# A change to a kernel

A Trainium2 kernel in Tile. Each change is traced through the code before it is run; then its result is given, and at the end why.

## The inputs

The reference program's inputs, by name, type and shape:

~~~text
x: float32 [16, 256, 256]
ctx_1024: float32 [16, 120, 256]
g_xattn: float32 [1]
g_ffn: float32 [1]
L0_xattn_pe: float32 [512, 64]
L0_xattn_W_in: float32 [256, 256]
L0_xattn_b_in: float32 [256]
L0_xattn_g_ln: float32 [256]
L0_xattn_beta_ln: float32 [256]
L0_xattn_Wp1: float32 [64, 320]
L0_xattn_bp1: float32 [320]
L0_xattn_Wp2: float32 [320, 256]
L0_xattn_bp2: float32 [256]
L0_xattn_a: float32 [1]
L0_xattn_g1: float32 [256]
L0_xattn_be1: float32 [256]
L0_xattn_W1a: float32 [256, 512]
L0_xattn_b1a: float32 [512]
L0_xattn_W1b: float32 [512, 256]
L0_xattn_b1b: float32 [256]
L0_xattn_g2: float32 [256]
L0_xattn_be2: float32 [256]
L0_xattn_W2a: float32 [256, 512]
L0_xattn_b2a: float32 [512]
L0_xattn_W2b: float32 [512, 256]
L0_xattn_b2b: float32 [256]
L0_ffn_Wm: float32 [256, 256]
L0_ffn_bm: float32 [256]
L0_ffn_expert_emb: float32 [32, 16]
L0_ffn_W1: float32 [16, 32, 128]
L0_ffn_b1: float32 [16, 128]
L0_ffn_W2: float32 [16, 128, 32]
L0_ffn_b2: float32 [16, 32]
L0_ffn_Wo: float32 [256, 256]
L0_ffn_bo: float32 [256]
~~~

## The kernel

This version passes the check below. Parts that the changes do not touch are left out, as marked.

~~~python
from contextlib import ExitStack
from functools import partial
from itertools import chain
import concourse.bass as bass
import concourse.tile as tile
from concourse import mybir
from concourse.masks import make_identity
from concourse._compat import with_exitstack
FP = mybir.dt.float32
FR = mybir.dt.float32r
I32 = mybir.dt.int32
AF = mybir.ActivationFunctionType
ALU = mybir.AluOpType
AX = mybir.AxisListType
PSUM = bass.MemoryType.PSUM
DRAM = bass.MemoryType.DRAM
P = 128
B, L, D = 16, 256, 256
S = 120
SH = S // 2
SQ = SH // 2
LF = 512
DPOS = 64
DP1 = DPOS + D
DFF = 2 * D
NM = DFF // P
H, HD, E, I = 8, 32, 16, 128
NT = B * L // P
NB = 8
TB = 512
EPS = 1e-5
PW = 320
CH = 8
NK = P // CH
KST = 3 * HD + 2
GE = 2
AHEAD = 2
COPIES = 4
LOG2E = 1.4426950408889634
MAGIC = 1.5 * 2**23 + 127
EXP2 = (-0.00132646, 0.00967162, -0.05550735, 0.2402224, -0.69314698)
GUESS = 0.703952253
CUBIC = 0.375 ** 0.5
NH = 3
WIN = L + SQ
N1 = 4
XB = 5
FINISH = 8 * 3 * D
ROUTE = 12 * TB + 6 * TB
MLP = 24 * TB + 12 * NM * D
IDLE = 2 * TB
PARTS = 1, 1, 1
HALVES = ("turn", "first", "turn", "first"), ("conv", "second", "conv", "second")
PREPARE = 20
LAG = 2
LOAD = E + 2
LASTS = 20, 20
SWITCH = 16, 16
COLS, at = {}, 0
# ... lines 60 to 65 left out
NCOL = at
ROWS_Z = {n: i * D for i, n in enumerate(("b_in", "g_ln", "beta_ln"))}
ROWS = {n: i * D for i, n in enumerate(("b1b", "b2b", "bo"))}
NROW = 3 * D
# ... lines 70 to 73 left out
):
    nc = tc.nc
    dram = ctx.enter_context(tc.tile_pool(name="dram", bufs=1, space=DRAM))
    base = ctx.enter_context(tc.tile_pool(name="base", bufs=1))
    const = ctx.enter_context(tc.tile_pool(name="const", bufs=1))
    small = ctx.enter_context(tc.tile_pool(name="small", bufs=2))
    x_tiles = x.rearrange("(t p) d -> p t d", p=P)
    out_tiles = out.rearrange("(t p) d -> p t d", p=P)
    cv = const.tile([P, NCOL], FP, name="cv")
    ident = const.tile([P, P], FP, name="ident")
    rev = const.tile([P, E], FP, name="rev")
    Y = const.tile([P, NT, D], FP, name="Y")
    mv1 = const.tile([P, NT, 2], FP, name="mv1")
    mv2 = const.tile([P, NT, 2], FP, name="mv2")
    mv3 = const.tile([P, NT, 2], FP, name="mv3")
    def col(name, i=0, n=P):
        c = COLS[name] + i
        return cv[0:n, c : c + 1]
    def scalar(name, func):
        t = const.tile([P, 1], FP, name=f"s_{name}")
        nc.scalar.activation(t, col(name), func)
        return t
    def split(hi, lo, src, scale, eng=None):
        eng = eng or nc.vector
        eng.tensor_scalar(hi, src, scale, None, ALU.mult)
        nc.vector.scalar_tensor_tensor(lo, src, scale, hi.bitcast(FP), ALU.mult, ALU.subtract)
    def rsqrt_eps(*args, **kwargs):
        gen = rsqrt_some(*args, **kwargs)
        try:
            while True:
                next(gen)
        except StopIteration as e:
            return e.value
    def rsqrt_some(name, v, n, parts=P, twice=False, pool=small, bufs=2):
        m = 2 * n if twice else n
        ve, r, t = (
            pool.tile([P, m], FP, name=f"{name}_{k}", tag=f"{name}_{k}", bufs=bufs)[0:parts]
# ... lines 111 to 131 left out
    def stats(mv, i, src, parts=P):
        st = small.tile([P, 6], FP, name="bn", tag="bn", bufs=4)[0:parts]
        nc.vector.bn_stats(st, src)
        nc.vector.bn_aggr(mv[0:parts, i, :], st)
    def offset(mean, r, n):
        off = small.tile([P, n], FP, name="off", tag=f"off{n}", bufs=4 if n == 4 else 2)
        nc.vector.scalar_tensor_tensor(off, mean, -1.0, r, ALU.mult, ALU.mult)
        return off
    def normed(dst, src, mv, t0, r, off=None):
        mean = mv[:, t0 : t0 + 4, 0]
        for j in range(4):
            c = slice(j, j + 1)
            if off is not None:
                nc.scalar.activation(
                    dst[:, j, :], src[:, j, :], AF.Identity, bias=off[:, c], scale=r[:, c]
                )
            else:
                nc.vector.tensor_scalar(
                    dst[:, j, :], src[:, j, :], mean[:, c], r[:, c], ALU.subtract, ALU.mult
                )
    def parted(dst, src, row, n):
        for j in range(0, 4, 4 // n):
            k = slice(j, j + 4 // n)
            nc.gpsimd.tensor_tensor(
                dst[:, k, :], src[:, k, :], row.unsqueeze(1).to_broadcast([P, 4 // n, D]), ALU.add
            )
    def three(out, pairs):
        n = len(pairs)
        for i, ((l_hi, l_lo), (r_hi, r_lo)) in enumerate(pairs):
            for j, (l, r) in enumerate(((l_hi, r_hi), (l_hi, r_lo), (l_lo, r_hi))):
                nc.tensor.matmul(
                    out=out, lhsT=l, rhs=r, start=(i == 0 and j == 0),
                    stop=(i == n - 1 and j == 2),
                )
    def shift_through(ps, w, be, b, dst):
        for m in range(NM):
            for k in range(2):
                nc.tensor.matmul(
                    out=ps[:, m : m + 1], lhsT=w[:, k, bass.ts(m, P)], rhs=col(be, k),
                    start=(k == 0), stop=(k == 1),
                )
            yield
        c = COLS[b]
        nc.vector.tensor_tensor(dst, ps[:, 0:NM], cv[:, c : c + NM], ALU.add)
    def pair(pool, name, shape, bufs=1):
        return tuple(
            pool.tile(shape, FR, name=f"{name}_{k}", tag=f"{name}_{k}", bufs=bufs)
            for k in ("hi", "lo")
        )
    def turn(job, bank, place=None):
        job.nt = place or pair(base, "nt", [P, 2, TB])
        for k in range(2):
            ps = bank("turn")
            for j in range(4):
                nc.tensor.transpose(ps[:, bass.ts(j, P)], job.n[:, j, bass.ts(k, P)], ident)
            hi, lo = (t[:, k] for t in job.nt)
            nc.scalar.copy(hi, ps)
            nc.vector.tensor_tensor(lo, ps, hi.bitcast(FP), ALU.subtract)
            yield 4 * P
    def project(ps, job, w, m):
        hi, lo = job.nt
        c = bass.ts(m, P)
        three(ps, [((w[0][:, k, c], w[1][:, k, c]), (hi[:, k], lo[:, k])) for k in range(2)])
    def first(job, bank, w, b, bh, by_table):
        job.s = []
        for m in range(NM):
            ps = bank("first")
            project(ps, job, w, m)
            if job.room:
                hi, lo, f = job.room(m)
            else:
                hi, lo = pair(s_in[0], "s", [P, TB], s_in[1])
                f = base.tile([P, TB], FP, name="silu", tag="silu", bufs=2)
            job.s.append((hi, lo))
            if by_table:
                nc.scalar.activation(hi, ps, AF.Silu, bias=b[:, m : m + 1])
                nc.scalar.activation(f, ps, AF.Silu, bias=b[:, m : m + 1])
            else:
                nc.scalar.activation(f, ps, AF.Tanh, bias=bh[:, m : m + 1], scale=0.5)
                nc.vector.tensor_scalar(f, f, 0.5, 0.5, ALU.mult, ALU.add)
                nc.vector.scalar_tensor_tensor(f, ps, b[:, m : m + 1], f, ALU.add, ALU.mult)
                nc.vector.tensor_copy(hi, f)
            eng = nc.vector if by_table and (m >= NM // 2 or job.by_vector) else nc.gpsimd
            eng.tensor_tensor(lo, f, hi.bitcast(FP), ALU.subtract)
            yield 6 * TB
    def second(job, bank, v, done, wide, bias=None):
        s = job.s
        def part(ps, j2, j, k, halves, whole):
            c = bass.ts(2 * j2 + j, P)
            for i, (l, r) in halves:
                nc.tensor.matmul(
                    out=ps[:, j, :], lhsT=s[k][l][:, c], rhs=v[r][:, k],
                    start=(k == 0 and i == 0 and not (whole and (j or bias))),
                    stop=(k == NM - 1 and i == 2 and not (whole and not j)),
                )
        halves = tuple(enumerate(((0, 0), (0, 1), (1, 0))))
        def two():
            return bank("second").rearrange("p (j d) -> p j d", j=2)
        if wide:
            both = [two(), two()]
            if bias:
                for ps in both:
                    nc.tensor.matmul(
                        out=ps, lhsT=bias[0], rhs=bias[1].unsqueeze(1).to_broadcast([2 * HD, 2, D]),
                        start=True, stop=False,
                    )
            for k in range(NM):
                for h in (halves[:2], halves[2:]):
                    for j in range(4):
                        part(both[j // 2], j // 2, j % 2, k, h, True)
                if k < NM - 1:
                    yield
            for j2 in range(2):
                done(j2, both[j2])
            yield
            return
        for j2 in range(2):
            ps = two()
            for j in range(2):
                for k in range(NM):
                    part(ps, j2, j, k, halves, False)
                if j == 0:
                    yield 3 * NM * D
            done(j2, ps)
            yield 3 * NM * D
    class Mlp2:
        def __init__(self, i, room=None):
            self.i, self.room, self.by_vector = i, room, False
        def stats(self):
            for t in range(4 * self.i, 4 * self.i + 4):
                stats(mv2, t, Y[:, t, :])
        def norms(self, *more):
            t0, jobs = 4 * self.i, (self, *more)
            n = 4 * len(jobs)
            r = rsqrt_eps(f"r2{n}", mv2[:, t0 : t0 + n, 1], n)
            for k, job in enumerate(jobs):
                job.r = r[:, 4 * k : 4 * k + 4]
        def load(self):
            t0 = 4 * self.i
            self.x = base.tile([P, 4, D], FP, name="xr", tag="xr")
            nc.sync.dma_start(self.x, x_tiles[:, t0 : t0 + 4, :])
        def prep(self, pool=base, name="n"):
            t0 = 4 * self.i
            self.n = pool.tile([P, 4, D], FP, name=name, tag=name)
            off = offset(mv2[:, t0 : t0 + 4, 0], self.r, 4) if self.i else None
            normed(self.n, Y[:, t0 : t0 + 4, :], mv2, t0, self.r, off)
        def stream(self):
            t0 = 4 * self.i
            nc.vector.scalar_tensor_tensor(
                self.x, Y[:, t0 : t0 + 4, :], tgx, self.x, ALU.mult, ALU.add
            )
            parted(self.x, self.x, tb2b, PARTS[0])
        def first(self, bank):
            return first(self, bank, w2, b2f, b2h, self.i < 2)
        def second(self, bank):
            t0 = 4 * self.i
            def done(j2, ps):
                y = Y[:, t0 + 2 * j2 : t0 + 2 * j2 + 2, :]
                nc.vector.scalar_tensor_tensor(
                    y, ps, tgx, self.x[:, 2 * j2 : 2 * j2 + 2, :], ALU.mult, ALU.add
                )
                for j in (t0 + 2 * j2, t0 + 2 * j2 + 1):
                    stats(mv3, j, Y[:, j, :])
            return second(self, bank, v2, done, self.i < 2)
# ... lines 296 to 310 left out
    NG = 4 * H
    grp = [P, NG, E]
    g_d = {}
    class Route:
        def __init__(self, i):
            self.i = i
        def norms(self):
            t0 = 4 * self.i
            self.r = rsqrt_eps("r3", mv3[:, t0 : t0 + 4, 1], 4)
        def prep(self):
            t0 = 4 * self.i
            y = Y[:, t0 : t0 + 4, :]
            self.n = base.tile([P, 4, D], FP, name="n", tag="n")
            off = offset(mv3[:, t0 : t0 + 4, 0], self.r, 4) if self.i else None
            normed(self.n, y, mv3, t0, self.r, off)
        def shift(self):
            y = Y[:, 4 * self.i : 4 * self.i + 4, :]
            parted(y, y, tbo, PARTS[2])
        def first(self, bank):
            self.t = pair(route, "t", [P, 2, TB])
            self.td = dram.tile([2, 2, P, TB], FP, name="t_d", tag="t_d", bufs=2)
            for q in range(2):
                hi, lo = (t[:, q] for t in self.t)
                ps = bank("first")
                project(ps, self, wm, q)
                nc.scalar.activation(hi, ps, AF.Identity, bias=col("bm", q))
                nc.vector.scalar_tensor_tensor(
                    lo, ps, col("bm", q), hi.bitcast(FP), ALU.add, ALU.subtract
                )
                for k, t in enumerate((hi, lo)):
                    nc.sync.dma_start(self.td[q, k], t.bitcast(FP))
                yield 6 * TB
        def second(self, bank):
            ps = bank("second")
            pairs = [((bd[0][:, q], bd[1][:, q]), tuple(t[:, q] for t in self.t)) for q in range(2)]
            three(ps, pairs)
            yield from self.choose(ps)
        def choose(self, ps):
            lg = route.tile([P, TB], FP, name="gt", tag="gt")
            nc.vector.transpose(lg, ps)
            lg = lg.rearrange("p (g e) -> p g e", e=E)
            def t3(name):
                return route.tile(grp, FP, name=name, tag=name)
            def t2(name):
                return small.tile([P, NG], FP, name=name, tag=name, bufs=1)
            def wide(t):
                return t.unsqueeze(2).to_broadcast(grp)
# ... lines 358 to 394 left out
            gt = route.tile([P, TB], FP, name="gt", tag="gt")
            nc.vector.transpose(gt, self.ex.rearrange("p g e -> p (g e)"))
            yield
            gd = dram.tile([H, COPIES, E, TB], FP, name="g_d", tag="g_d", bufs=2)
            for k in range(COPIES):
                nc.sync.dma_start(gd[:, k], gt)
            g_d[self.i] = gd
    def some(gen, n=1):
        for _ in range(n):
            next(gen, None)
    def fetch_gates(n, t):
        per = 2 * E // GE
        i, q, e = n // per, n % per // (E // GE), n % (E // GE) * GE
        src = bass.AP(
            tensor=g_d[i].tensor, offset=g_d[i].offset + (4 * q * COPIES * E + e) * TB,
            ap=[[E * TB, 4 * COPIES], [0, HD // COPIES], [1, GE * TB]],
        )
        nc.sync.dma_start(t.rearrange("p e t -> p (e t)"), src)
    def load_stacks(i, td):
        for q in range(2):
            t = stacks[(2 * i + q) % 3]
            for part, k in enumerate((0, 1, 0)):
                nc.sync.dma_start(
                    t[bass.ts(part, HD)].bitcast(FP), td[q, k].rearrange("(h r) t -> r h t", r=HD)
                )
    def lay_some(job, j):
        v = job.lay.rearrange("p j d -> p (j d)").rearrange("p (b j t) -> p b j t", j=4, t=HD)
        for k in range(j, j + 2):
            nc.vector.transpose(v[:, :, k, :], job.n[:, k, :])
    def lay_down(job):
        job.laid = dram.tile([2 * P, TB], FP, name="laid_d", tag="laid_d", bufs=4)
        for a in range(4):
            nc.sync.dma_start(
                job.laid.rearrange("(b i) (a c) -> a i b c", i=HD, a=4)[a],
                job.lay[bass.ts(a, HD)]
                .rearrange("p j d -> p (j d)")
                .rearrange("p (b c) -> p b c", c=P),
            )
    def fetch(job):
        t = base.tile([P, 4, D], FP, name="n", tag="n")
        job.turned = t.rearrange("p j d -> p (j d)").rearrange("p (k c) -> p k c", k=2)
        nc.sync.dma_start(job.turned, job.laid.rearrange("(k f) c -> f k c", k=2))
    with ExitStack() as ph:
        banks = {
            name: ph.enter_context(tc.tile_pool(name=f"b_{name}", bufs=2, space=PSUM))
            for name in ("turn", "first", "second", "conv")
        }
        def bank(name):
            return banks[name].tile([P, TB], FP, name=f"b_{name}", tag=f"b_{name}")
        first_p = ph.enter_context(tc.tile_pool(name="first_p", bufs=1, side="right"))
        early = ph.enter_context(tc.tile_pool(name="early", bufs=2, side="right"))
        s_in = early, NM + 2
        cst = ph.enter_context(ExitStack())
        conv_p = cst.enter_context(tc.tile_pool(name="conv_p", bufs=1, side="right"))
        front_st = ph.enter_context(ExitStack())
        front = front_st.enter_context(tc.tile_pool(name="front", bufs=1))
        zn = conv_p.tile([P, P // 2, 2, 3 * B], FP, name="zn")
        w1 = tuple(first_p.tile([P, 2, DFF], FR, name=f"w1_{k}", bufs=1) for k in ("hi", "lo"))
        v1 = tuple(first_p.tile([P, NM, D], FR, name=f"v1_{k}", bufs=1) for k in ("hi", "lo"))
        filt_d = dram.tile([D, 2 * PW], FP, name="filt_d")
        xs, hankel = {}, {}
        bc = front.tile([P, NROW], FP, name="bc", bufs=1)
        def row(name):
            return bc[:, ROWS[name] : ROWS[name] + D]
        def load_x(i):
            if i in (2, 3):
                xs[i] = conv_p.tile([P, 4, D], FP, name="xt", tag="xt", bufs=2)
            else:
                xs[i] = early.tile([P, 4, D], FP, name="xb", tag="xb", bufs=XB - 2)
            queue = nc.gpsimd if i > 1 else nc.sync
            queue.dma_start(xs[i], x_tiles[:, 4 * i : 4 * i + 4, :])
        def hank_tile():
            return conv_p.tile([P, CH * WIN], FP, name="hk", tag="hk", bufs=NH)
# ... lines 468 to 480 left out
        def staged(src, k, n, queue):
            t = first_p.tile([P, 4 * D], FP, name="stage", tag="stage", bufs=2)
            t = t.rearrange("p (k n) -> p k n", n=n)[:, 0:k]
            queue.dma_start(t, src)
            return t
# ... lines 486 to 496 left out
        w_in = front.tile([P, 2, D], FP, name="w_in")
# ... lines 498 to 505 left out
        def load_ctx(g, queue=nc.scalar):
            queue.dma_start(ctx_sb[g], ctx_r[:, :, bass.ts(g, 4 * P)])
        load_ctx(0)
        b_in = front.tile([P, D], FP, name="b_in")
        nc.scalar.dma_start(b_in, rows_z[0:D].partition_broadcast(P))
        gz = front.tile([P, 2, P], FP, name="gz")
# ... lines 512 to 532 left out
        ones = front.tile([P, 8 * TB // P], FR, name="ones")
        nc.gpsimd.memset(ones.bitcast(FP), 1.0)
        nc.scalar.copy(ones, ones.bitcast(FP))
        unit = dram.tile([P, 8 * TB // P], FP, name="unit")
        pick = early.tile([2 * HD, P], FR, name="pick", bufs=1)
# ... lines 538 to 541 left out
        low = slice(HD, 2 * HD)
        def two_parts(t, src):
            nc.vector.tensor_copy(t, src[0 : 2 * HD])
            nc.vector.tensor_tensor(t[low], src[low], t[low].bitcast(FP), ALU.subtract)
        pick_z = front.tile([P, P], FR, name="pick_z")
# ... lines 547 to 552 left out
        both = front.tile([P, P], FP, name="both")
# ... lines 554 to 559 left out
        for w in (w_in[:, 0], w_in[:, 1], b_in):
            mean = front.tile([P, 1], FP, name="w_mean", tag="w_mean", bufs=3)
# ... lines 562 to 564 left out
        bz = front.tile([P, P], FR, name="bz")
# ... lines 566 to 571 left out
        b1_in = early.tile([2 * HD, D], FR, name="b1_in", bufs=1)
        two_parts(b1_in, row("b1b"))
        nc.gpsimd.memset(zn[:, :, :, B : 2 * B], 0.0)
        filt = front.tile([P, 2, 2, PW], FP, name="filt")
        nc.gpsimd.memset(filt, 0.0)
        ea = scalar("a", AF.Exp)
        nea = const.tile([P, 1], FP, name="nea")
# ... lines 579 to 609 left out
        ss = front.tile([P, 32], FP, name="ss")
        class Context:
            def __init__(self, half):
                self.half = half
            def product(self):
                self.ss = ss[:, bass.ts(self.half, 16)]
                for t in range(4):
# ... lines 617 to 631 left out
                    sq = front.tile([P, 4, P], FP, name="sq", tag="sq")
# ... lines 633 to 641 left out
        def context_root(half):
            c = bass.ts(half, 16)
            var = bank("turn")[:, 0:16]
            nc.tensor.matmul(out=var, lhsT=both, rhs=ss[:, c], start=True, stop=True)
            return rsqrt_eps("rz", var, 16, pool=front)
# ... lines 647 to 666 left out
        def roots(first, last):
            for _ in some_roots(first, last):
                pass
        def some_roots(first, last):
            n, t = 4 * (last - first), slice(4 * first, 4 * last)
            r = yield from rsqrt_some(f"r1{first}", mv1[:, t, 1], n, twice=True, pool=early, bufs=1)
            both = [(r[:, k : k + n], offset(mv1[:, t, 0], r[:, k : k + n], n)) for k in (n, 0)]
            for i in range(first, last):
                c = bass.ts(i - first, 4)
                root[i] = [(r[:, c], off[:, c]) for r, off in both]
        def early_roots(first, last):
            for i in range(first, last):
                waits = 6 if i >= XB else 0
                while i not in xs:
                    yield
                for _ in range(waits):
                    yield
                for j in range(4):
                    stats(mv1, 4 * i + j, xs[i][:, j, :])
                    if j % 2:
                        yield
            yield from some_roots(first, last)
            yield
        class Mlp1:
            room, by_vector = None, False
            def __init__(self, i):
                self.i = i
            def norms(self):
                i = self.i
                self.x = xb = xs[i]
                if i < 2:
                    for j in range(4):
                        stats(mv1, 4 * i + j, xb[:, j, :])
                    roots(i, i + 1)
            def prep(self):
                self.prep_n()
                self.prep_x()
            def prep_n(self):
                i, xb = self.i, self.x
                r, off = root[i][0]
                self.n = early.tile([P, 4, D], FP, name="n1", tag="n1")
                normed(self.n, xb, mv1, 4 * i, r, off if i > N1 else None)
            def prep_x(self):
                r, off = root[self.i][1]
                normed(self.x, self.x, mv1, 4 * self.i, r, off)
            def first(self, bank):
                return first(self, bank, w1, b1f, None, True)
            def second(self, bank):
                def done(j2, ps):
                    nonlocal done_b
                    xb = self.x[:, 2 * j2 : 2 * j2 + 2, :]
                    t = 4 * self.i + 2 * j2
                    y = Y[:, t : t + 2, :]
                    d = done_k * CH
                    def part(t, c):
                        return t.rearrange("p j (g d) -> p j g d", g=2)[:, :, :, c]
                    was, to_be = slice(0, d), slice(d, P)
                    if d:
                        x_c, y_c = part(xb, was), part(y, was)
                        nc.vector.tensor_tensor(x_c, part(ps, was), x_c, ALU.add)
                        nc.gpsimd.tensor_tensor(y_c, x_c, y_c, ALU.mult)
                    if d < P:
                        nc.vector.tensor_tensor(
                            part(y, to_be), part(ps, to_be), part(xb, to_be), ALU.add
                        )
                    done_b += 1
                return second(self, bank, v1, done, True, (pick, b1_in))
        y4 = Y.rearrange("p (b h) (g d) -> p h b g d", h=2, g=2)
        turned = {}
        def conv_mm(n):
            hk = hankel.pop(n)
            outs = [bank("conv") for g in range(2)]
            t = conv_p.tile([P, 2, L], FP, name="cvs", tag="cvs", bufs=2)
            for i in range(4):
                e, k = i // 2, i % 2
                for g, ps in enumerate(outs):
                    rows = slice(g * hw, g * hw + SH)
                    for c in range(4):
                        nc.tensor.matmul(
# ... lines 746 to 749 left out
                        )
            for g, ps in enumerate(outs):
                nc.scalar.copy(t[:, g], ps[:, 0:L])
            turned[n] = t
            if n + NH < NK:
                load_hankel(n + NH)
        def conv_turn(n):
            nonlocal done_k
            t = turned.pop(n)
            ps = bank("turn")
            for h in range(2):
                for g in range(2):
# ... lines 762 to 773 left out
        def conv():
            for k in range(NK):
                conv_mm(k)
                if k:
                    conv_turn(k - 1)
                yield
            conv_turn(NK - 1)
            yield
        b1f, b2f, b2h = (const.tile([P, NM], FP, name=n) for n in ("b1f", "b2f", "b2h"))
        def gained(t, g, w):
            for k in range(2):
                split(w[0][:, k], w[1][:, k], t[:, k], col(g, k))
        m0 = Mlp1(0)
        Context(0).product()
        for _ in context_norm(0, context_root(0), range(2, 16, 3)):
# ... lines 789 to 794 left out
        gained(w1a, "g1", w1)
        nc.scalar.copy(v1[0], w1b)
        nc.gpsimd.tensor_tensor(v1[1], w1b, v1[0].bitcast(FP), ALU.subtract)
        jobs = [m0] + [Mlp1(i) for i in range(1, NB)]
        jobs[1].norms()
        jobs[1].prep()
        for _ in shift_through(bank("first"), w1a, "be1", "b1a", b1f):
            pass
        for _ in turn(m0, bank):
            pass
        m0.by_vector = True
        rest = context_norm(1, rz, range(2))
        some(rest, 7)
        for m, _ in enumerate(m0.first(bank)):
            some(rest, 5)
        for i in range(2, XB):
            load_x(i)
        t_w2 = staged(W2a.rearrange("(c p) n -> p c n", p=P), 2, DFF, nc.gpsimd)
        t_v2 = staged(W2b.rearrange("(c p) n -> p c n", p=P), NM, D, nc.gpsimd)
        tb2b = const.tile([P, D], FP, name="tb2b")
        nc.vector.tensor_scalar(tb2b, row("b2b"), tgx, None, ALU.mult)
        tbo = const.tile([P, D], FP, name="tbo")
        nc.vector.tensor_scalar(tbo, row("bo"), tgf, None, ALU.mult)
        front_st.close()
        late = ctx.enter_context(tc.tile_pool(name="late", bufs=1))
        w2 = pair(late, "w2", [P, 2, DFF])
        v2 = pair(late, "v2", [P, NM, D])
        def halves(parts, src):
            nc.scalar.copy(parts[0], src)
            nc.gpsimd.tensor_tensor(parts[1], src, parts[0].bitcast(FP), ALU.subtract)
        def early_weights():
            yield from shift_through(bank("first"), t_w2, "be2", "b2a", b2f)
            nc.vector.tensor_scalar(b2h, b2f, 0.5, None, ALU.mult)
            yield
            gained(t_w2, "g2", w2)
            yield
            halves(v2, t_v2)
            yield
        def units(t):
            nc.sync.dma_start(
                t[3 * HD : KST].rearrange("p h t -> p (h t)").bitcast(FP),
                unit.rearrange("(r p) c -> r (p c)", r=2),
            )
        def late_weights():
            t_wm = staged(Wm.rearrange("(c p) n -> p c n", p=P), 2, D, nc.sync)
            t = first_p.tile([P, 4 * D], FP, name="stage", tag="stage", bufs=2)
            t = t.rearrange("p (q c) -> p q c", c=P)[:, 0:2]
            nc.gpsimd.memset(t, 0.0)
            for q in range(2):
                for g in range(4):
                    nc.sync.dma_start(t[bass.ts(g, HD), q, bass.ts(4 * q + g, E)], emb)
            yield
            halves(wm, t_wm)
            halves(bd, t)
            yield
            ts = []
            for q in range(2):
                ee = slice(8 * q, 8 * q + 8)
                t = first_p.tile([P, 4 * D], FP, name="stage", tag="stage", bufs=2)
                t = t.rearrange("p (e i) -> p e i", i=I)[0:KST]
                for g in range(3):
                    nc.sync.dma_start(t[bass.ts(g, HD)], W1[ee].rearrange("e h i -> h e i"))
                for k in range(2):
                    nc.sync.dma_start(
                        t[3 * HD + k : 3 * HD + k + 1], b1[ee].unsqueeze(0)
                    )
                ts.append((wst[0:KST, ee], t))
            nc.sync.dma_start(w2s, W2.rearrange("e i o -> i e o"))
            yield
            low = slice(2 * HD, 3 * HD + 1)
            for w, t in ts:
                nc.scalar.copy(w, t)
                nc.gpsimd.tensor_tensor(w[low], t[low], w[low].bitcast(FP), ALU.subtract)
            yield
            t = staged(Wo.rearrange("(c p) n -> p c n", p=P), 2, D, nc.sync)
            yield
            halves(wo, t)
            yield
        side, weights, since = conv(), chain(early_roots(2, 3), early_roots(3, XB), early_weights(), early_roots(XB, NB)), 0
        def mixed(gen, n=9):
            nonlocal since
            for _ in range(n):
                if next(gen, gen) is gen:
                    break
                since += 1
                if since % 2 == 0:
                    some(side)
                some(weights, 1 + (since % 2 if since < 24 else 0))
        def mlps1(first, last):
            for n in range(first, last):
                job, nxt, soon = (jobs[k] if k < NB else None for k in (n, n + 1, n + 2))
                if soon:
                    soon.norms()
                rest = job.second(bank)
                mixed(rest, 1)
                if nxt:
                    mixed(turn(nxt, bank))
                ahead = nxt.first(bank) if nxt else iter(())
                for gen in (rest, ahead, rest, ahead):
                    mixed(gen, 1)
                mixed(rest)
                if n < 2:
                    load_x(n + XB)
                elif n == 2:
                    xs[NB - 1] = conv_p.tile([P, 4, D], FP, name="xt", tag="xt", bufs=2)
                    nc.gpsimd.dma_start(xs[NB - 1], x_tiles[:, 4 * (NB - 1) :, :])
                if n < last - 1:
                    soon.prep_n()
                else:
                    some(side, NK + 1)
                    whole(weights)
                    mlp20.stats()
                mixed(ahead)
                if n < last - 1:
                    soon.prep_x()
            mlp20.norms()
        def whole(*gens):
            for gen in gens:
                for _ in gen:
                    pass
# ... lines 915 to 917 left out
        late2 = ctx.enter_context(tc.tile_pool(name="late2", bufs=1))
        route = ctx.enter_context(tc.tile_pool(name="route", bufs=1))
        wm = pair(late2, "wm", [P, 2, D])
        bd = pair(late2, "bd", [P, 2, P])
        wst = late2.tile([P, E, I], FR, name="wst")
        wo = pair(late2, "wo", [P, 2, D])
        w2s = late2.tile([I, E, HD], FP, name="w2s")
        stacks = [late2.tile([P, 4, TB], FR, name=f"stack{k}") for k in range(3)]
        def last_bank(_):
            return bank("conv")
        def room(m):
            f = route.tile([P, TB], FP, name="silu0", tag=("c", "d")[m % 2])
            return stacks[0][:, m], stacks[1][:, m], f
        place = tuple(stacks[2][:, 2 * k : 2 * k + 2] for k in range(2))
        mlp20.room = room
        routes = {i: Route(i) for i in range(1, NB)}
        mlps = {i: Mlp2(i) for i in range(2, NB)}
        weights = late_weights()
        mlp20.prep()
        some(weights)
        mlp20.load()
        mlp20.stream()
        whole(jobs[4].second(bank))
        load_x(NB - 1)
        jobs[5].norms()
        jobs[5].prep()
        some(weights)
        whole(turn(mlp20, last_bank, place))
        whole(turn(jobs[5], bank))
        some(weights)
        ahead = jobs[5].first(bank)
        mlp21.stats()
        whole(mlp20.first(last_bank))
        mlps[2].stats()
        some(ahead, 2)
        mlp21.norms(mlps[2])
        mlp21.prep(early, "n1")
        whole(mlp20.second(last_bank))
        mlp21.load()
        for t in stacks[:2]:
            units(t)
        whole(ahead)
        route0.norms()
        route0.prep()
        rest = jobs[5].second(bank)
        whole(rest)
        jobs[6].norms()
        jobs[6].prep()
        whole(turn(route0, last_bank, place))
        whole(turn(mlp21, bank))
        whole(route0.first(last_bank))
        jobs[7].norms()
        jobs[7].prep_n()
        route0.shift()
        mlp21.stream()
        ahead = mlp21.first(bank)
        some(ahead, 2)
        whole(turn(jobs[6], bank, place))
        def lay(job):
            job.lay = early.tile([P, 4, D], FP, name="n1", tag="n1")
            for j in (0, 2):
                lay_some(job, j)
            lay_down(job)
        def behind_it():
            yield from ahead
            yield from turn(jobs[7], bank)
            jobs[7].prep_x()
            yield from mlp21.second(bank)
            yield from jobs[6].first(bank)
            free.append(place)
            a, m = routes[1], mlps[2]
            a.norms()
            a.prep()
            rest, soon = jobs[6].second(bank), jobs[7].first(bank)
            for gen in (rest, soon, rest, soon, rest):
                yield next(gen)
            lay(a)
            some(weights)
            yield
            yield from rest
            m.prep()
            for _ in soon:
                some(stats_3)
                yield
            some(weights)
            lay(m)
            fetch(m)
            nc.scalar.activation(gelu, cv[:, 0:1], AF.Gelu)
            some(weights)
            for _ in jobs[7].second(bank):
                some(stats_3)
                yield
        def early_stats(first, last):
            for t in range(4 * first, 4 * last):
                stats(mv2, t, Y[:, t, :])
                if t % 2:
                    yield
        stats_3 = early_stats(3, 7)
        gelu = small.tile([P, 1], FP, name="gelu", tag="gelu", bufs=1)
        free, rest = [], behind_it()
        for n, _ in enumerate(route0.second(last_bank)):
            if n == 0:
                load_stacks(0, route0.td)
                some(rest)
            some(rest)
        while not free:
            some(rest)
        first_gates = [stacks[2][:, 2 * k : 2 * k + 2].bitcast(FP) for k in range(2)]
        for n, t in enumerate(first_gates):
            fetch_gates(n, t)
        whole(rest)
        whole(stats_3)
        whole(weights)
    with ExitStack() as ph:
        hps_p, eo_p, aux_p = (
            ph.enter_context(tc.tile_pool(name=name, bufs=2, space=PSUM))
            for name in ("hps", "eo", "aux")
        )
        hid_p = ph.enter_context(tc.tile_pool(name="hid", bufs=6, side="right"))
        exps = ph.enter_context(tc.tile_pool(name="exps", bufs=1, side="right"))
        combs, gates, due, now = {}, {}, {}, 0
        def later(d, f, *args):
            due.setdefault(now + d, []).append(partial(f, *args))
        def spawn(d, gen):
            def go():
                if next(gen, gen) is not gen:
                    later(1, go)
            later(d, go)
        def bank():
            return aux_p.tile([P, TB], FP, name="aux", tag="aux")
        def load_gates(n):
            t = exps.tile([P, GE, TB], FP, name="gates", tag="gates", bufs=AHEAD + 1)
            fetch_gates(n, t)
            gates[n] = t
        def hidden(i, q, e, g2):
            st = stacks[(2 * i + q) % 3]
            ps = hps_p.tile([I, 2, TB], FP, name="hps", tag="hps")
            for g in range(2):
                nc.tensor.matmul(
                    out=ps[:, g, :], lhsT=wst[0:KST, e, :], rhs=st[0:KST, 2 * g2 + g, :],
                    start=True, stop=True,
                )
            t = hid_p.tile([I, 2, TB], FP, name="hid", tag="hid")
            nc.scalar.activation(t, ps, AF.Gelu)
            return t
        def combine(n, i, q, e, hid):
            gs = gates[n // GE][:, e % GE, :]
            if e % GE == GE - 1:
                gates.pop(n // GE)
            eo = eo_p.tile([P, TB], FP, name="eo", tag="eo")
            for g in range(4):
                nc.tensor.matmul(
                    out=eo[bass.ts(g, HD)], lhsT=w2s[:, e, :], rhs=hid[g // 2][:, g % 2, :],
                    start=True, stop=True,
                )
            if e == 0:
                combs[i, q] = exps.tile([P, TB], FP, name="comb", tag="comb", bufs=2)
            comb = combs[i, q]
            to = comb if e == 0 else exps.tile([P, TB], FP, name="part", tag="part", bufs=2)
# ... lines 1077 to 1081 left out
        def parts_of(i, q, comb):
            high, low = combs[i, q] = pair(exps, "split", [P, TB], 2)
            nc.vector.tensor_copy(high, comb)
            eng = nc.gpsimd if i + 1 < NB else nc.vector
            eng.tensor_tensor(low, comb, high.bitcast(FP), ALU.subtract)
        def finish(i):
            for j2 in range(2):
                ps = bank().rearrange("p (j d) -> p j d", j=2)
                for j in range(2):
                    c = bass.ts(2 * j2 + j, P)
                    three(ps[:, j, :], [
                        (tuple(t[:, c] for t in combs[i, q]), (wo[0][:, q], wo[1][:, q]))
                        for q in range(2)
                    ])
                    if j:
                        later(1, finished, i, j2, ps)
                    yield
        def finished(i, j2, ps):
            t0 = 4 * i + 2 * j2
            yy = Y[:, t0 : t0 + 2, :]
            nc.vector.scalar_tensor_tensor(yy, ps, tgf, yy, ALU.mult, ALU.add)
            later(1, nc.sync.dma_start, out_tiles[:, t0 : t0 + 2, :], yy)
        def half(ps, job, w, m, k):
            hi, lo = job.nt
            c = bass.ts(m, P)
            for j, (l, r) in enumerate(((0, hi), (1, hi), (0, lo))):
                nc.tensor.matmul(
                    out=ps, lhsT=w[l][:, k, c], rhs=r[:, k],
                    start=(k == 0 and j == 0), stop=(k == 1 and j == 2),
                )
        def heads(job):
            job.t = pair(route, "t", [P, 2, TB])
            job.td = dram.tile([2, 2, P, TB], FP, name="t_d", tag="t_d", bufs=2)
            for q in range(2):
                ps = bank()
                for k in range(2):
                    half(ps, job, wm, q, k)
                    if k:
                        later(1, headed, job, q, ps)
                    yield
        def headed(job, q, ps):
            hi, lo = (t[:, q] for t in job.t)
            nc.scalar.activation(hi, ps, AF.Identity, bias=col("bm", q))
            nc.vector.scalar_tensor_tensor(
                lo, ps, col("bm", q), hi.bitcast(FP), ALU.add, ALU.subtract
            )
            for k, t in enumerate((hi, lo)):
                later(1 + k, nc.sync.dma_start, job.td[q, k], t.bitcast(FP))
        def logits(job):
            ps = bank()
            for q in range(2):
                rs = tuple(t[:, q] for t in job.t)
                for j, (l, r) in enumerate(((0, 0), (0, 1), (1, 0))):
                    nc.tensor.matmul(
                        out=ps, lhsT=bd[l][:, q], rhs=rs[r], start=(q == 0 and j == 0),
                        stop=(q == 1 and j == 2),
                    )
                if q:
                    spawn(1, job.choose(ps))
                yield
        def layer(job):
            job.s = []
            for m in range(NM):
                ps = bank()
                for k in range(2):
                    half(ps, job, w2, m, k)
                    if k:
                        later(1, silu, job, m, ps)
                    yield
        def silu(job, m, ps):
            f, u = (base.tile([P, TB], FP, name=n, tag="silu", bufs=2) for n in ("silu", "u"))
            nc.scalar.activation(f, ps, AF.Tanh, bias=b2h[:, m : m + 1], scale=0.5)
            nc.scalar.activation(u, ps, AF.Identity, bias=b2h[:, m : m + 1], scale=0.5)
            hi, lo = pair(exps, "s", [P, TB], NM)
            job.s.append((hi, lo))
            nc.vector.scalar_tensor_tensor(f, f, 1.0, u, ALU.add, ALU.mult)
            nc.vector.tensor_copy(hi, f)
            nc.gpsimd.tensor_tensor(lo, f, hi.bitcast(FP), ALU.subtract)
        def layer2(job):
            for j2 in range(2):
                ps = bank().rearrange("p (j d) -> p j d", j=2)
                for j in range(2):
                    c = bass.ts(2 * j2 + j, P)
                    for k in range(NM):
                        for i, (l, r) in enumerate(((0, 0), (0, 1), (1, 0))):
                            nc.tensor.matmul(
                                out=ps[:, j, :], lhsT=job.s[k][l][:, c], rhs=v2[r][:, k],
                                start=(k == 0 and i == 0), stop=(k == NM - 1 and i == 2),
                            )
                        if k == NM - 1 and j:
                            later(1, gated, job, j2, ps)
                        if k % 2:
                            yield
        def gated(job, j2, ps):
            t0 = 4 * job.i + 2 * j2
            nc.vector.scalar_tensor_tensor(
                Y[:, t0 : t0 + 2, :], ps, tgx, job.x[:, 2 * j2 : 2 * j2 + 2, :], ALU.mult, ALU.add
            )
            for j in range(2):
                later(1, stats, mv3, t0 + j, Y[:, t0 + j, :])
        def norm_some(job, mv, j):
            t0 = 4 * job.i + j
            for k in range(2):
                nc.vector.tensor_scalar(
                    job.n[:, j + k, :], Y[:, t0 + k, :], mv[:, t0 + k, 0:1],
                    job.r[:, j + k : j + k + 1], ALU.subtract, ALU.mult,
                )
        def normal(job, mv):
            job.n = base.tile([P, 4, D], FP, name="n", tag="n")
            norm_some(job, mv, 0)
            yield
            norm_some(job, mv, 2)
            job.lay = exps.tile([P, 4, D], FP, name="laid", tag="laid")
            lay_some(job, 0)
            yield
            lay_some(job, 2)
            later(1, lay_down, job)
        def split_laid(job):
            job.nt = pair(base, "nt", [P, 2, TB])
            for k in range(2):
                hi, lo = (t[:, k].rearrange("p (j a t) -> p j a t", j=4, t=HD) for t in job.nt)
                src = job.turned[:, k].rearrange("p (a j t) -> p j a t", j=4, t=HD)
                nc.vector.tensor_copy(hi, src)
                nc.gpsimd.tensor_tensor(lo, src, hi.bitcast(FP), ALU.subtract)
                yield
        def stream(job):
            t0 = 4 * job.i
            job.x = base.tile([P, 4, D], FP, name="xr", tag="xr")
            nc.sync.dma_start(job.x, x_tiles[:, t0 : t0 + 4, :])
            for _ in range(3):
                yield
            for j in range(0, 4, 2):
                v = job.x[:, j : j + 2, :]
                nc.vector.scalar_tensor_tensor(
                    v, Y[:, t0 + j : t0 + j + 2, :], tgx, v, ALU.mult, ALU.add
                )
                yield
                nc.gpsimd.tensor_tensor(
                    v, v, tb2b.unsqueeze(1).to_broadcast([P, 2, D]), ALU.add
                )
        def shifted(job):
            for j in range(4):
                t = 4 * job.i + j
                nc.gpsimd.tensor_tensor(Y[:, t, :], Y[:, t, :], tbo, ALU.add)
                yield
        def late_stats():
            yield from early_stats(7, NB)
            r = yield from rsqrt_some("r2", mv2[:, 12:NT, 1], NT - 12)
            for i in range(3, NB):
                mlps[i].r = r[:, 4 * i - 12 : 4 * i - 8]
        def begun(i):
            a, m, m3 = routes.get(i + 1), mlps.get(i + 2), mlps.get(i + 3)
            if i == 0:
                at = {"split": 6, "heads": range(8, 12), "logits": (12, 13)}
                yield (0,), partial(spawn, 0, split_laid(m))
                yield (2,), partial(fetch, a)
                yield (15,), partial(spawn, 0, shifted(a))
                yield (8,), partial(spawn, 0, stream(m))
                yield (1,), partial(spawn, 0, late_stats())
                yield sorted(2 * (2, 3, 4, 5)), layer(m)
                yield range(18, 26), layer2(m)
            else:
                at = {"split": 5, "heads": range(7, 11), "logits": (11, 12)}
                if a:
                    yield (2,), partial(fetch, a)
                    yield (15,), partial(spawn, 0, shifted(a))
                if m:
                    yield range(0, 4), layers.pop(i + 2)
                    yield (8,), partial(spawn, 0, stream(m))
                    yield range(18, 26), layer2(m)
                yield (4, 5, 13, 14), finish(i - 1)
            if a:
                yield (at["split"],), partial(spawn, 0, split_laid(a))
                yield at["heads"], heads(a)
                yield at["logits"], logits(a)
                if i == 0:
                    yield (E - LAG + 1,), lambda: units(stacks[2])
                yield (E - LAG + 1,), lambda: load_stacks(i + 1, a.td)
            if m:
                yield (28,), lambda: spawn(0, rooted(routes[i + 2]))
            if m3:
                yield (8,), partial(spawn, 0, normal(m3, mv2))
                yield (22,), partial(fetch, m3)
                yield (25,), partial(spawn, 0, split_laid(m3))
                layers[i + 3] = layer(m3)
                yield range(28, 32), layers[i + 3]
        layers = {}
        def rooted(job):
            job.norms()
            yield
            yield from normal(job, mv3)
        def run_due():
            for f in due.pop(now, ()):
                f()
        gates.update(enumerate(first_gates))
        per = 2 * E
        steps = [(i, q, e) for i in range(NB) for q in range(2) for e in range(E)]
        hids = {n: [hidden(*steps[n], g2) for g2 in range(2)] for n in range(LAG)}
        for n, step in enumerate(steps):
            now = n
            i, s = n // per, n % per
            if s == 0:
                at_step = {}
                for when, what in begun(i):
                    for w in when:
                        at_step.setdefault(w, []).append(what)
            more = n + LAG < len(steps)
            if more:
                hids[n + LAG] = [hidden(*steps[n + LAG], 0)]
            combine(n, *step, hids.pop(n))
            if more:
                hids[n + LAG].append(hidden(*steps[n + LAG], 1))
            if n % GE == GE - 1 and n // GE + AHEAD < len(steps) // GE:
                load_gates(n // GE + AHEAD)
            run_due()
            for what in at_step.get(s, ()):
                if callable(what):
                    what()
                else:
                    next(what)
            run_due()
        for _ in range(2):
            now += 1
            run_due()
        whole(finish(NB - 1))
        for _ in range(3):
            now += 1
            run_due()
def kernel(**inputs):
    import numpy as np
    import concourse.bacc as bacc
    from concourse.bass_utils import run_bass_kernel_spmd
    given = {k: np.asarray(v) for k, v in inputs.items()}
    xa = {k[len("L0_xattn_") :]: v for k, v in given.items() if k.startswith("L0_xattn_")}
    ff = {k[len("L0_ffn_") :]: v for k, v in given.items() if k.startswith("L0_ffn_")}
    cols = np.zeros((P, NCOL), np.float32)
    def put(name, v):
        v = v.reshape(-1, v.shape[-1]) if v.ndim > 1 else v.reshape(-1, min(P, v.shape[0]))
        cols[: v.shape[1], COLS[name] : COLS[name] + v.shape[0]] = v.T
    put("bp1", xa["bp1"][: 2 * P])
# ... lines 1322 to 1325 left out
    put("b2", np.tile(ff["b2"], (1, P // HD)))
# ... lines 1327 to 1335 left out
    args = {
# ... lines 1337 to 1347 left out
        "W2": ff["W2"],
        "Wo": ff["Wo"],
    }
    nc = bacc.Bacc("TRN2", target_bir_lowering=False, num_devices=1)
    arrays, aps = {}, []
    for name, a in args.items():
        a = np.ascontiguousarray(a)
        arrays[f"in_{name}"] = a
        aps.append(
            nc.dram_tensor(
# ... lines 1358 to 1360 left out
    aps.append(nc.dram_tensor("out_0", (B * L, D), FP, kind="ExternalOutput").ap())
    with tile.TileContext(nc, schedule_with_timeline_sim=True) as tc:
        block_kernel(tc, *aps)
    r = run_bass_kernel_spmd(nc, [arrays], core_ids=[0])
    return r.results[0]["out_0"].reshape(B, L, D)
~~~

## The check

Each version is built for the chip and then run in the instruction-level simulator with its race detector on. The run must end, and the outputs must be finite and agree with the reference within bounds. A version can fail by a data race, a semaphore race, a deadlock, NaN or inf, wrong values, a read of memory that it has not written, or a refusal by the build. The simulator fills memory that was never written with NaN and refuses most reads of bytes that still belong to an earlier tile. Tile gives a tile its slot at its first write; tiles of one tag take their slots in the order in which the code first writes them, while other ready work may be reordered; a deadlock over slots is found when the kernel is built.

## Change 1, to the kernel above

~~~diff
--- before.py
+++ after.py
@@ -847,8 +847,7 @@
             halves(wm, t_wm)
             halves(bd, t)
             yield
-            ts = []
-            for q in range(2):
+            def experts(q):
                 ee = slice(8 * q, 8 * q + 8)
                 t = first_p.tile([P, 4 * D], FP, name="stage", tag="stage", bufs=2)
                 t = t.rearrange("p (e i) -> p e i", i=I)[0:KST]
@@ -858,17 +857,21 @@
                     nc.sync.dma_start(
                         t[3 * HD + k : 3 * HD + k + 1], b1[ee].unsqueeze(0)
                     )
-                ts.append((wst[0:KST, ee], t))
-            nc.sync.dma_start(w2s, W2.rearrange("e i o -> i e o"))
-            yield
-            low = slice(2 * HD, 3 * HD + 1)
-            for w, t in ts:
+                return wst[0:KST, ee], t
+            def experts_split(w, t):
+                low = slice(2 * HD, 3 * HD + 1)
                 nc.scalar.copy(w, t)
                 nc.gpsimd.tensor_tensor(w[low], t[low], w[low].bitcast(FP), ALU.subtract)
-            yield
-            t = staged(Wo.rearrange("(c p) n -> p c n", p=P), 2, D, nc.sync)
-            yield
-            halves(wo, t)
+            t_wo = staged(Wo.rearrange("(c p) n -> p c n", p=P), 2, D, nc.sync)
+            some_experts = experts(0)
+            nc.sync.dma_start(w2s, W2.rearrange("e i o -> i e o"))
+            yield
+            halves(wo, t_wo)
+            t = experts(1)
+            yield
+            experts_split(*some_experts)
+            yield
+            experts_split(*t)
             yield
         side, weights, since = conv(), chain(early_roots(2, 3), early_roots(3, XB), early_weights(), early_roots(XB, NB)), 0
         def mixed(gen, n=9):
@@ -942,20 +945,21 @@
         jobs[5].norms()
         jobs[5].prep()
         some(weights)
+        whole(turn(jobs[5], bank))
+        ahead = jobs[5].first(bank)
+        some(ahead, 2)
         whole(turn(mlp20, last_bank, place))
-        whole(turn(jobs[5], bank))
         some(weights)
-        ahead = jobs[5].first(bank)
         mlp21.stats()
         whole(mlp20.first(last_bank))
         mlps[2].stats()
-        some(ahead, 2)
         mlp21.norms(mlps[2])
         mlp21.prep(early, "n1")
         whole(mlp20.second(last_bank))
         mlp21.load()
         for t in stacks[:2]:
             units(t)
+        some(weights)
         whole(ahead)
         route0.norms()
         route0.prep()
@@ -983,7 +987,11 @@
             yield from turn(jobs[7], bank)
             jobs[7].prep_x()
             yield from mlp21.second(bank)
-            yield from jobs[6].first(bank)
+            soon = jobs[6].first(bank)
+            for n, _ in enumerate(soon):
+                if n == 1:
+                    some(weights)
+                yield
             free.append(place)
             a, m = routes[1], mlps[2]
             a.norms()
@@ -992,7 +1000,6 @@
             for gen in (rest, soon, rest, soon, rest):
                 yield next(gen)
             lay(a)
-            some(weights)
             yield
             yield from rest
             m.prep()
@@ -1003,7 +1010,6 @@
             lay(m)
             fetch(m)
             nc.scalar.activation(gelu, cv[:, 0:1], AF.Gelu)
-            some(weights)
             for _ in jobs[7].second(bank):
                 some(stats_3)
                 yield
@@ -1019,7 +1025,7 @@
             if n == 0:
                 load_stacks(0, route0.td)
                 some(rest)
-            some(rest)
+            some(rest, 2 if n < 3 else 1)
         while not free:
             some(rest)
         first_gates = [stacks[2][:, 2 * k : 2 * k + 2].bitcast(FP) for k in range(2)]
@@ -1238,7 +1244,7 @@
                 yield (15,), partial(spawn, 0, shifted(a))
                 yield (8,), partial(spawn, 0, stream(m))
                 yield (1,), partial(spawn, 0, late_stats())
-                yield sorted(2 * (2, 3, 4, 5)), layer(m)
+                yield (2, 3, 4, 5, 6, 7, 14, 15), layer(m)
                 yield range(18, 26), layer2(m)
             else:
                 at = {"split": 5, "heads": range(7, 11), "logits": (11, 12)}
~~~

### Trace

1. The diff, in order.
   - `late_weights`: the `Wo` staging moves ahead of the experts. `experts(q)` and `experts_split` replace the `ts` loop. Tag `stage` (bufs=2); tiles `wo`, `wst`, `w2s`.
   - Mid phase: `turn(jobs[5])` and two steps of `jobs[5].first` move ahead of `turn(mlp20, last_bank, place)`. Banks `turn`, `first`, `conv`; tags `nt`, `s`, `silu`.
   - One `some(weights)` is added after the `units` loop.
   - `behind_it`: `jobs[6].first` becomes a loop with `some(weights)` at n == 1, and two later `some(weights)` go.
   - The `route0.second` loop takes two steps of `rest` while n < 3.
   - `begun(0)`: `layer(m)` runs at steps (2, 3, 4, 5, 6, 7, 14, 15) instead of 2,2,3,3,4,4,5,5. Tags `aux`, `nt`, `s`, `silu`.

2. Does the `stage` rotation still close? The late tiles are, in order: t_wm, the bd block, t_wo, experts(0), experts(1). With two slots, t_wo needs t_wm released, and its last reads are in `halves(wm, t_wm)` at call 2. Experts(0) needs the bd block released, also at call 2. Experts(1) needs t_wo, and `halves(wo, t_wo)` stands directly before `t = experts(1)`. Every release precedes its successor in the code, so no slot cycle forms here.

3. Are all weights written before their readers? Six resumptions are needed for all the work.
   - Calls 1 and 2 stand where they stood.
   - Call 3 follows `turn(mlp20...)`: t_wo, experts(0) and w2s are loaded.
   - Call 4 follows `units`: wo halves and experts(1) loads.
   - Call 5 is at n == 1 in `jobs[6].first`: split of experts 0-7.
   - Call 6 is the remaining `some(weights)` after `for _ in soon`: split of experts 8-15.
   - `whole(weights)` ends the generator.

   `wm` and `bd` are written at call 2, before `route0.first` and `route0.second`. The matmuls that read `wst`, `w2s` and `wo` are all in the second phase. The returned pair is `(wst[0:KST, ee], t)`, so `experts_split(*some_experts)` binds the same views as before. `low` is 64..96 in both versions. The operands are unchanged in kind: a ScalarE copy, and a GpSimd subtract on SBUF only.

4. Does moving `jobs[5]` ahead of `mlp20` cross slots? `turn(mlp20, last_bank, place)` writes `stacks[2]`, not tag `nt`, and uses `conv` banks. `turn(jobs[5], bank)` takes `nt` and `turn` banks. `jobs[5].first` takes four `s` pairs out of six, while `mlp20.room` supplies `stacks[0]`, `stacks[1]` and tags c/d. The earlier holders of `s`, `jobs[4].s`, are finished by `whole(jobs[4].second(bank))`. The next `nt` taker is `turn(mlp21, bank)`, after `whole(ahead)`. The next `n1` taker is `mlp21.prep(early, "n1")`, after both turns. Nothing crosses.

5. Does the faster pumping of `rest` reach something early? The loop in `behind_it` still yields four times, and `free.append(place)` still follows all of `jobs[6].first`, whose matmuls read `stacks[2]`. `fetch_gates` into `stacks[2]` stays after `while not free`, and also after the `route0.second` loop has run to its end and set `g_d[0]`. The `rest` side uses banks turn, first and second; `route0.second(last_bank)` uses `conv`. The middle of `choose` is not printed, so its yield count stays open; the order between those two events holds for any count.

6. Now `begun(0)`. `layer(m)` with m = mlps[2] has 2 x NM = 8 yields, so the eight listed steps run it fully:
   - m=0 at 2 and 3, m=1 at 4 and 5, m=2 at 6 and 7, m=3 at 14 and 15.
   - Each `half(ps, job, w2, m, k)` reads `hi, lo = job.nt`, that is, mlps[2].nt.

   `layer2(m)` starts at 18, and the last `silu` falls due at step 16, so `job.s[3]` exists by then. On `aux`, code order is: layer m0, m1, m2, heads q0 (8, 9), heads q1 (10, 11), logits (12, 13), layer m3 (14, 15), layer2.

7. Who owns mlps[2].nt until step 15? `split_laid` does `job.nt = pair(base, "nt", [P, 2, TB])`, and `pair` defaults to bufs=1, so tags nt_hi and nt_lo have one slot each. `split_laid(m)` is spawned at step 0 and fills them at steps 0 and 1. For i == 0, `at = {"split": 6, ...}`, and `yield (at["split"],), partial(spawn, 0, split_laid(a))` makes routes[1] take a new pair of the same tags. Its first write, `nc.vector.tensor_copy(hi, src)`, comes in the second `run_due()` of step 6.
   - Before: the last `half` of `layer(m)` was at step 5, so mlps[2].nt had no reader after step 6 began.
   - After: m=2, k=1 at step 7, and all of m=3 at steps 14 and 15, still read mlps[2].nt.

   So routes[1].nt cannot get its slot until the matmuls of steps 14 and 15 are done.

8. Could the scheduler lift those matmuls ahead of step 6's copy? The step 7 matmuls could be lifted: their `aux` tile was first written at step 6, and their inputs are ready. For m=3, `ps = bank()` is a new `aux` tile, first written at step 14 by its k=0 matmul. Tiles of one tag are first written in code order, so this tile comes after heads q0, heads q1 and logits. The first write of heads q0's tile is `half(ps, job, wm, 0, 0)` with job = routes[1], and it reads routes[1].nt. The cycle:
   - routes[1].nt waits for the release of mlps[2].nt;
   - that release waits for the layer m=3 matmuls;
   - those wait for their `aux` tile, which comes behind heads q0 in the tag;
   - heads q0 waits for routes[1].nt.

   No line breaks it: `nt` has one slot, and in the `aux` order three tiles, heads q0 first, stand between m=2 and m=3.

9. Could it show instead as a read of another tile's data? The slot is handed over only on release, and the release depends on every accessor, including those of steps 14 and 15. The routes[1] copy is therefore held rather than allowed to overwrite. The steady state i >= 1 stays consistent: its layer runs at 28..31 and then 0..3, and its split comes at 5.

10. Weighing. The `stage` rotation, the moved `jobs[5]` work and the pumping of `rest` all close. The new step list of `layer(m)` leaves mlps[2].nt live across the reallocation of a one-slot tag, and the `aux` order shuts the only way around it. This cycle does not depend on timing, and a slot deadlock is found when the kernel is built, before any value is computed. The forecast is a deadlock.

Verdict before the run: it deadlocks (chance of passing: 4 in 100).

### Result

The version deadlocked.

~~~text
DeadlockException: Deadlock detected!
Tile gates_3599 (needed by I-3600, InstDMACopy from kernel.py::412) is waiting for a slot of tag 'gates' (without tag= or offset=, a tile's tag is its name) of pool 'exps' (bufs=3); all of that tag's slots are held by gates_3410, gates_3473, gates_3535.
Tile nt_hi_3513 (needed by I-3515, InstTensorCopy from kernel.py::1210) is waiting for a slot of tag 'nt_hi' (without tag= or offset=, a tile's tag is its name) of pool 'base' (bufs=1); all of that tag's slots are held by nt_hi_3330.
If the tiles on a line above must be live at the same time, raise bufs= for their tag or give some of them another tag.
  line 1368, in kernel: with tile.TileContext(nc, schedule_with_timeline_sim=True) as tc:
~~~

## Trying a fix

Steps 6 to 8 of the trace already hold this fault: nt_hi_3330 is the mlps[2] tile in the single nt_hi slot, and nt_hi_3513, needed by I-3515 at line 1210, is the routes[1] tile. gates_3599 likely queues behind the same stall. The eight steps of layer(m) must end before that split.

~~~diff
--- before.py
+++ after.py
@@ -1245,5 +1245,5 @@
                 yield (8,), partial(spawn, 0, stream(m))
                 yield (1,), partial(spawn, 0, late_stats())
-                yield (2, 3, 4, 5, 6, 7, 14, 15), layer(m)
+                yield (2, 3, 3, 4, 4, 5, 5, 6), layer(m)
                 yield range(18, 26), layer2(m)
             else:
~~~

At step 6 the last layer(m) call precedes the routes[1] split in at_step, and the split starts only in the second run_due. Every reader of mlps[2].nt then comes before its successor. The last silu falls at step 7, before heads at 8, and aux never needs a third tile in code order. The work stays spread over five steps. The main risk is a second fault in the reordered weights or the faster pumping, which the build failure hid. Chance of passing: 90 in 100.

The patched version passed the check.

The run confirms that the change passes the check once `layer(m)` ends at step 6; the patched version was not run on a chip. The patch cures the fault and adds no order of its own. It gives up the calls at 7, 14 and 15, so every call of `layer(m)` again comes before the heads and logits. The wait of `gates_3599` went away with the same edit, so it depended on this stall; how the stall reached it stays unshown, since part of `combine` is left out. The printed code shows no second place to mend.

## Why change 1 failed

The rule, from the check's text and the message: a tile gets its slot at its first write, in code order within a tag, and waits for the holder's last access. A one-slot tag therefore needs every read of the old tile placed before the new tile's first write, unless the scheduler can lift the reads. Before the change, `layer(m)` ended at step 5, ahead of the split at 6.

On a chip. The build stops while the instructions are being ordered, so no program exists and nothing reaches a chip.

The trace in hindsight. Step 7 decided it, by setting the one-slot `nt` reallocation at step 6 against the later reads; step 8 shut the escape through the `aux` order. Both hold. The result agrees with step 9's view that the copy is held rather than allowed to overwrite. The trace did not foresee the `gates` wait. Step 5 met left-out lines of `choose` but relied only on the loop running to its end. The patched version keeps the moves in steps 2 to 5 and passed, which agrees with the trace there.

To carry over. When a step table delays reads of a tile in a one-slot tag, check that the last read still precedes the next tile's first write in code order. If it does not, check whether a second tag's first-write order, here `aux`, keeps the scheduler from lifting those reads ahead.
